# Inverse standard deviation of the three window-phase layer norms moved to ScalarE as exp(-0.5·ln(var + eps)), with explicit activation-table loads

A Trainium2 kernel in raw Bass, reviewed for correctness before it was run.

## The reference

~~~python
import numpy as np
import jax
import jax.numpy as jnp
def _softmax(x, axis=-1):
    return jax.nn.softmax(x, axis=axis)
def _gelu(x):
    return jax.nn.gelu(x, approximate=True)
def _silu(x):
    return jax.nn.silu(x)
def _sigmoid(x):
    return jax.nn.sigmoid(x)
def _layernorm(x, axis=-1, eps=1e-05):
    m = jnp.mean(x, axis=axis, keepdims=True)
    v = jnp.var(x, axis=axis, keepdims=True)
    return (x - m) / jnp.sqrt(v + eps)
def _scatter_add(tgt, idx, src, axis=0):
    return tgt.at[idx].add(src)
def _segment_sum(src, seg, n):
    return jax.ops.segment_sum(src, seg, n)
kernel_name = 'mk_conv_attn_hybrid_d2_conv_nhwc128_r4_942bb1'
def setup_inputs(seed: int=0):
    np.random.seed(seed)
    _w = jnp.asarray
    def _rec_inputs():
        import jax
        import jax.numpy as jnp
        _gk = jax.random.key(seed)
        x = -0.0002091 + 1 * jax.random.normal(jax.random.fold_in(_gk, 1), (16, 56, 56, 32), jnp.float32)
        return x
    x = _rec_inputs()
    def _L0_conv_setup():
        import jax, jax.numpy as jnp
        import numpy as np
        WS = 7
        SHIFT = 3
        NH = 4
        def _rel_index(ws: int) -> np.ndarray:
            coords = np.stack(np.meshgrid(np.arange(ws), np.arange(ws), indexing='ij'), -1).reshape(-1, 2)
            d = coords[:, None, :] - coords[None, :, :]
            idx = (d[..., 0] + ws - 1) * (2 * ws - 1) + d[..., 1] + ws - 1
            return idx.reshape(-1).astype(np.int32)
        def _ln(x, g, b, eps=1e-05):
            m = x.mean(-1, keepdims=True)
            v = ((x - m) ** 2).mean(-1, keepdims=True)
            return (x - m) / jnp.sqrt(v + eps) * g + b
        key = jax.random.key(seed)
        ks = jax.random.split(key, 14)
        B, H, W, C = (16, 56, 56, 32)
        hidden = int(C * 4.0)
        s = 0.02
        return {'x': jax.random.normal(ks[0], (B, H, W, C), jnp.float32), 'norm1_g': jnp.ones((C,), jnp.float32), 'norm1_b': jnp.zeros((C,), jnp.float32), 'qkv_w': jax.random.normal(ks[1], (3 * C, C), jnp.float32) * s, 'qkv_b': jnp.zeros((3 * C,), jnp.float32), 'out_w': jax.random.normal(ks[2], (C, C), jnp.float32) * s, 'out_b': jnp.zeros((C,), jnp.float32), 'pe_table': jax.random.normal(ks[3], (NH, (2 * WS - 1) ** 2), jnp.float32) * s, 'norm2_g': jnp.ones((C,), jnp.float32), 'norm2_b': jnp.zeros((C,), jnp.float32), 'mlp_w1': jax.random.normal(ks[4], (hidden, C), jnp.float32) * s, 'mlp_b1': jnp.zeros((hidden,), jnp.float32), 'mlp_w2': jax.random.normal(ks[5], (C, hidden), jnp.float32) * s, 'mlp_b2': jnp.zeros((C,), jnp.float32)}
    _L0_conv_all = _L0_conv_setup()
    _L0_conv_in = {k: v for k, v in _L0_conv_all.items() if k in ('norm1_g', 'norm1_b', 'qkv_w', 'qkv_b', 'out_w', 'out_b', 'pe_table', 'norm2_g', 'norm2_b', 'mlp_w1', 'mlp_b1', 'mlp_w2', 'mlp_b2')}
    del _L0_conv_all
    def _L1_attn_setup():
        import jax, jax.numpy as jnp
        import numpy as np
        B, S, D = (4, 1024, 32)
        key = jax.random.key(seed)
        ks = jax.random.split(key, 4)
        scale = 1.0 / np.sqrt(D)
        return {'x': jax.random.normal(ks[0], (B, S, D), dtype=jnp.float32), 'Wq': jax.random.normal(ks[1], (D, D), dtype=jnp.float32) * scale, 'bq': jnp.zeros((D,), dtype=jnp.float32), 'Wk': jax.random.normal(ks[2], (D, D), dtype=jnp.float32) * scale, 'bk': jnp.zeros((D,), dtype=jnp.float32), 'Wv': jax.random.normal(ks[3], (D, D), dtype=jnp.float32) * scale, 'bv': jnp.zeros((D,), dtype=jnp.float32)}
    _L1_attn_all = _L1_attn_setup()
    _L1_attn_in = {k: v for k, v in _L1_attn_all.items() if k in ('Wq', 'bq', 'Wk', 'bk', 'Wv', 'bv')}
    del _L1_attn_all
    def _L1_ffn_setup():
        import jax, jax.numpy as jnp
        import numpy as np
        B, S, D, E, H, O, K = (128, 512, 32, 16, 128, 32, 8)
        key = jax.random.key(seed)
        k0, k1, k2, k3 = jax.random.split(key, 4)
        x = jax.random.normal(k0, (B, S, D), dtype=jnp.float32)
        gate_w = jax.random.normal(k1, (E, D), dtype=jnp.float32) * (1.0 / np.sqrt(D))
        gate_b = jnp.zeros((E,), dtype=jnp.float32)
        weight1 = jax.random.uniform(k2, (E, D + 1, H), dtype=jnp.float32, minval=-1.0, maxval=1.0) * (1.0 / np.sqrt(D + 1))
        weight2 = jax.random.uniform(k3, (E, H + 1, O), dtype=jnp.float32, minval=-1.0, maxval=1.0) * (1.0 / np.sqrt(H + 1))
        return {'x': x, 'gate_w': gate_w, 'gate_b': gate_b, 'weight1': weight1, 'weight2': weight2}
    _L1_ffn_all = _L1_ffn_setup()
    _L1_ffn_in = {k: v for k, v in _L1_ffn_all.items() if k in ('gate_w', 'gate_b', 'weight1', 'weight2')}
    del _L1_ffn_all
    return {'x': x, 'L0_conv_norm1_g': _L0_conv_in['norm1_g'], 'L0_conv_norm1_b': _L0_conv_in['norm1_b'], 'L0_conv_qkv_w': _L0_conv_in['qkv_w'], 'L0_conv_qkv_b': _L0_conv_in['qkv_b'], 'L0_conv_out_w': _L0_conv_in['out_w'], 'L0_conv_out_b': _L0_conv_in['out_b'], 'L0_conv_pe_table': _L0_conv_in['pe_table'], 'L0_conv_norm2_g': _L0_conv_in['norm2_g'], 'L0_conv_norm2_b': _L0_conv_in['norm2_b'], 'L0_conv_mlp_w1': _L0_conv_in['mlp_w1'], 'L0_conv_mlp_b1': _L0_conv_in['mlp_b1'], 'L0_conv_mlp_w2': _L0_conv_in['mlp_w2'], 'L0_conv_mlp_b2': _L0_conv_in['mlp_b2'], 'L1_attn_Wq': _L1_attn_in['Wq'], 'L1_attn_bq': _L1_attn_in['bq'], 'L1_attn_Wk': _L1_attn_in['Wk'], 'L1_attn_bk': _L1_attn_in['bk'], 'L1_attn_Wv': _L1_attn_in['Wv'], 'L1_attn_bv': _L1_attn_in['bv'], 'L1_ffn_gate_w': _L1_ffn_in['gate_w'], 'L1_ffn_gate_b': _L1_ffn_in['gate_b'], 'L1_ffn_weight1': _L1_ffn_in['weight1'], 'L1_ffn_weight2': _L1_ffn_in['weight2']}
def reference(x, L0_conv_norm1_g, L0_conv_norm1_b, L0_conv_qkv_w, L0_conv_qkv_b, L0_conv_out_w, L0_conv_out_b, L0_conv_pe_table, L0_conv_norm2_g, L0_conv_norm2_b, L0_conv_mlp_w1, L0_conv_mlp_b1, L0_conv_mlp_w2, L0_conv_mlp_b2, L1_attn_Wq, L1_attn_bq, L1_attn_Wk, L1_attn_bk, L1_attn_Wv, L1_attn_bv, L1_ffn_gate_w, L1_ffn_gate_b, L1_ffn_weight1, L1_ffn_weight2):
    import jax
    import jax.numpy as jnp
    def _L0_conv_ref(x, norm1_g, norm1_b, qkv_w, qkv_b, out_w, out_b, pe_table, norm2_g, norm2_b, mlp_w1, mlp_b1, mlp_w2, mlp_b2):
        import jax, jax.numpy as jnp
        import numpy as np
        WS = 7
        SHIFT = 3
        NH = 4
        def _rel_index(ws: int) -> np.ndarray:
            coords = np.stack(np.meshgrid(np.arange(ws), np.arange(ws), indexing='ij'), -1).reshape(-1, 2)
            d = coords[:, None, :] - coords[None, :, :]
            idx = (d[..., 0] + ws - 1) * (2 * ws - 1) + d[..., 1] + ws - 1
            return idx.reshape(-1).astype(np.int32)
        def _ln(x, g, b, eps=1e-05):
            m = x.mean(-1, keepdims=True)
            v = ((x - m) ** 2).mean(-1, keepdims=True)
            return (x - m) / jnp.sqrt(v + eps) * g + b
        B, H, W, C = x.shape
        nH, nW = (H // WS, W // WS)
        L = WS * WS
        hd = C // NH
        h = _ln(x, norm1_g, norm1_b)
        h = jnp.roll(h, (SHIFT, SHIFT), (1, 2))
        h = h.reshape(B, nH, WS, nW, WS, C).transpose(0, 1, 3, 2, 4, 5).reshape(B * nH * nW, L, C)
        qkv = h @ qkv_w.T + qkv_b
        q, k, v = jnp.split(qkv, 3, axis=-1)
        to_heads = lambda t: t.reshape(-1, L, NH, hd).transpose(0, 2, 1, 3)
        q, k, v = (to_heads(q), to_heads(k), to_heads(v))
        idx = jnp.asarray(_rel_index(WS))
        bias = pe_table[:, idx].reshape(NH, L, L)
        scores = jnp.einsum('nhqd,nhkd->nhqk', q, k) / jnp.sqrt(jnp.float32(hd)) + bias[None]
        attn = jax.nn.softmax(scores, axis=-1)
        o = jnp.einsum('nhqk,nhkd->nhqd', attn, v).transpose(0, 2, 1, 3).reshape(-1, L, C)
        o = o @ out_w.T + out_b
        o = o.reshape(B, nH, nW, WS, WS, C).transpose(0, 1, 3, 2, 4, 5).reshape(B, H, W, C)
        h2 = _ln(o, norm2_g, norm2_b)
        y = jax.nn.gelu(h2 @ mlp_w1.T + mlp_b1, approximate=False) @ mlp_w2.T + mlp_b2
        return y
    def _L1_attn_ref(x, Wq, bq, Wk, bk, Wv, bv):
        import jax, jax.numpy as jnp
        import numpy as np
        B, S, D = (4, 1024, 32)
        q = jnp.einsum('bsd,de->bse', x, Wq) + bq
        k = jnp.einsum('bsd,de->bse', x, Wk) + bk
        v = jnp.einsum('bsd,de->bse', x, Wv) + bv
        d = x.shape[-1]
        scores = jnp.einsum('bqd,bkd->bqk', q, k) / jnp.sqrt(jnp.asarray(d, x.dtype))
        attn = jax.nn.softmax(scores, axis=-1)
        out = jnp.einsum('bqk,bkd->bqd', attn, v)
        return out + x
    def _L1_ffn_ref(x, gate_w, gate_b, weight1, weight2):
        import jax, jax.numpy as jnp
        import numpy as np
        B, S, D, E, H, O, K = (128, 512, 32, 16, 128, 32, 8)
        Bn, Sn, Dn = x.shape
        logits = jnp.einsum('bsd,ed->bse', x, gate_w) + gate_b
        probs = jax.nn.softmax(logits, axis=1)
        vals, idx = jax.lax.top_k(probs.transpose(0, 2, 1), K)
        topv = vals.transpose(0, 2, 1)
        topi = idx.transpose(0, 2, 1)
        flat_idx = topi.reshape(Bn, K * E)
        gathered = jnp.take_along_axis(x, flat_idx[:, :, None], axis=1)
        gathered = gathered.reshape(Bn, K, E, Dn)
        pooled = jnp.einsum('bked,bke->bed', gathered, topv)
        ones = jnp.ones((E, Bn, 1), dtype=x.dtype)
        h = jnp.concatenate([pooled.transpose(1, 0, 2), ones], axis=-1)
        h = jax.nn.gelu(jnp.einsum('ebd,edh->ebh', h, weight1), approximate=False)
        h = jnp.concatenate([h, ones], axis=-1)
        out = jnp.einsum('ebh,eho->ebo', h, weight2)
        out = out.transpose(1, 0, 2)
        weighted = jnp.einsum('beo,bke->bkeo', out, topv).reshape(Bn, K * E, O)
        outputs = jnp.zeros((Bn, Sn, O), dtype=x.dtype)
        outputs = outputs.at[jnp.arange(Bn)[:, None], flat_idx].add(weighted)
        return outputs
    def _gn(v, G=32, eps=1e-05):
        B_, H_, W_, C_ = v.shape
        g = v.reshape(B_, H_, W_, G, C_ // G)
        m = jnp.mean(g, axis=(1, 2, 4), keepdims=True)
        s = jnp.var(g, axis=(1, 2, 4), keepdims=True)
        return ((g - m) / jnp.sqrt(s + eps)).reshape(v.shape)
    def _ln_c(v, eps=1e-06):
        m = jnp.mean(v, axis=-1, keepdims=True)
        s = jnp.var(v, axis=-1, keepdims=True)
        return (v - m) / jnp.sqrt(s + eps)
    def _ln_t(v, eps=1e-05):
        m = jnp.mean(v, axis=-1, keepdims=True)
        s = jnp.var(v, axis=-1, keepdims=True)
        return (v - m) / jnp.sqrt(s + eps)
    def _to_tokens(v):
        B_, H_, W_, C_ = v.shape
        return v.reshape(B_, H_ * W_, C_)
    def _from_tokens(t, like):
        return t.reshape(like.shape)
    x = x + _L0_conv_ref(_gn(x), L0_conv_norm1_g, L0_conv_norm1_b, L0_conv_qkv_w, L0_conv_qkv_b, L0_conv_out_w, L0_conv_out_b, L0_conv_pe_table, L0_conv_norm2_g, L0_conv_norm2_b, L0_conv_mlp_w1, L0_conv_mlp_b1, L0_conv_mlp_w2, L0_conv_mlp_b2)
    t = _to_tokens(x)
    t = t + _L1_attn_ref(_ln_t(t), L1_attn_Wq, L1_attn_bq, L1_attn_Wk, L1_attn_bk, L1_attn_Wv, L1_attn_bv)
    t = t + _L1_ffn_ref(_ln_t(t), L1_ffn_gate_w, L1_ffn_gate_b, L1_ffn_weight1, L1_ffn_weight2)
    x = _from_tokens(t, x)
    return x
_drawn_inputs = setup_inputs
def setup_inputs(seed=0):
    import zlib
    import numpy as np
    out = dict(_drawn_inputs(seed))
    spreads = {'L0_conv_norm1_g': (1.0, 0.6),
     'L0_conv_norm1_b': (0.0, 0.8),
     'L0_conv_qkv_b': (0.0, 0.8),
     'L0_conv_out_b': (0.0, 0.457),
     'L0_conv_norm2_g': (1.0, 0.6),
     'L0_conv_norm2_b': (0.0, 0.8),
     'L0_conv_mlp_b1': (0.0, 0.486),
     'L0_conv_mlp_b2': (0.0, 0.1),
     'L1_attn_bq': (0.0, 0.8),
     'L1_attn_bk': (0.0, 2.0),
     'L1_attn_bv': (0.0, 0.1),
     'L1_ffn_gate_b': (0.0, 0.8)}
    factors = {'L0_conv_qkv_w': 8.0,
     'L0_conv_out_w': 8.0,
     'L0_conv_pe_table': 50.267,
     'L0_conv_mlp_w1': 4.148,
     'L0_conv_mlp_w2': 2.818,
     'L1_ffn_gate_w': 8.0,
     'L1_ffn_weight1': 8.0,
     'L1_ffn_weight2': 8.0}
    for name, (base, spread) in spreads.items():
        noise = np.random.default_rng([zlib.crc32(name.encode()), seed]).standard_normal(out[name].shape)
        drawn = base * np.exp(spread * noise) if base else spread * noise
        out[name] = jnp.asarray(drawn.astype(out[name].dtype))
    for name, factor in factors.items():
        out[name] = (out[name] * factor).astype(out[name].dtype)
    return out
~~~

## The kernel before

This version passed the check below.

Parts that the change does not touch are left out, as marked.

~~~python
from contextlib import ExitStack
import numpy as np
import concourse.bass as bass
from concourse import mybir
F32 = mybir.dt.float32
F16 = mybir.dt.float16
ALU = mybir.AluOpType
ACT = mybir.ActivationFunctionType
AX_X = mybir.AxisListType.X
B, H, W, C = 16, 56, 56, 32
S = H * W
WS, SHIFT, NH = 7, 3, 4
HD = C // NH
HIDDEN = 4 * C
L = WS * WS
GB = 4
G = B // GB
NC = H // WS
CT = WS * W
NU = W // WS // 2
HALO = H + SHIFT
SP = W // 2
PI = S // SP
T = 128
NT = -(-S // T)
TL = S - (NT - 1) * T
KN = 448
NK = S // KN
QC = 4 * T
NQ = -(-S // QC)
E, TOP, EH = 16, 8, 128
DEPTH = 4
LAG = 2
PB = 8
NEG = -3.0e38
VS_REP, VS_FOLD, VS_BV = 1, 5, 6
VS_GN = VS_BV + 2 + 2 * G
VS_STAGE0 = VS_GN + 2
CONST = {}
_at = 0
for _n, _w in (("ident", 128), ("negident", 128), ("center", 128), ("mean", 128), ("vhead", 2 * C), ("blk4", GB),
               ("head4", NH), ("blk8", PB), ("vmix", 128), ("lo_q", 1), ("lo_k", 1), ("one", 8), ("eps", 1)):
    CONST[_n] = (_at, _w)
    _at += _w
NCONST = _at
def shape_constants():
# ... lines 47 to 69 left out
    put("one", 1.0)
    put("eps", 1e-5)
    return c
def conv_attention_moe(nc, a, cst_d, out):
    ctx = ExitStack()
    with ctx:
        ctx.enter_context(nc.allow_non_contiguous_dma("small weights, token rows"))
        def sb(name, shape, dt=F32):
            return ctx.enter_context(nc.sbuf_tensor(name, shape, dt))
        def sem(name):
            return ctx.enter_context(nc.semaphore(name))
        xa_d = nc.dram_tensor("xa_scratch", (B * C, S), F32, kind="Internal").ap()
        res_d = nc.dram_tensor("res_scratch", (B * C, S), F32, kind="Internal").ap()
# ... lines 83 to 111 left out
        ARENA = 21600
# ... lines 113 to 123 left out
        sq = carve(CT)
        sd = carve(3 * CT).rearrange("p (k n) -> p k n", k=3)
        rs = carve(3 * CT).rearrange("p (k n) -> p k n", k=3)
        xn = carve(2 * CT).rearrange("p (i n) -> p i n", i=2)
        xn2 = carve(CT)
# ... lines 129 to 173 left out
        ps = ctx.enter_context(nc.psum_tensor("ps", [128, 8, 512], F32))
        def cv(name, parts=128, at_=0):
            o, w = CONST[name]
            return cst[at_:at_ + parts, o:o + w]
# ... lines 178 to 193 left out
        conv = {n: sem("conv_" + n) for n in (
            "xg", "qz", "kz", "score", "vprod", "bias", "max", "sub", "exp", "sum", "rsum", "prob", "ptrans", "pcopy_a",
            "pcopy_b", "vcopy", "av", "oc", "hid", "gelu", "y", "t1", "rt", "stored")}
        ln = [{n: sem(f"norm{k + 1}_{n}") for n in ("center", "square", "var", "std", "rstd", "norm")} for k in range(3)]
        att = {n: sem("attn_" + n) for n in (
            "load", "prod", "hi", "vprod", "vcopy", "score1", "mxp", "maxall", "mrow", "score2", "exp",
# ... lines 200 to 204 left out
        VB_, PT_, XB, YB, ZB = 2, 3, 5, 6, 7
# ... lines 206 to 225 left out
        NSTEP = len(steps2)
# ... lines 227 to 240 left out
        NV = -(-NT // 7)
        FP = NK * NT
        AHEAD = 5 * NK
        EARLY = 14
# ... lines 245 to 251 left out
        NJ = len(jobs)
# ... lines 253 to 259 left out
        JB = (4, 5, 3, 7)
# ... lines 261 to 268 left out
        SB = 3
# ... lines 270 to 284 left out
        LN_AT = 8
        NX = -(-NT // 4)
# ... lines 287 to 364 left out
        def _(pool):
# ... lines 366 to 387 left out
            def residual(n):
# ... lines 389 to 391 left out
                pool.tensor_tensor(rt[:, :], t1[:, :], xa[:, :], ALU.add).then_inc(conv["rt"], 1)
            def chunk(it, post=True, pre=True):
                for u in range(NU):
                    v = it * NU + u
                    if u + 1 < NU or pre:
                        probabilities(v + 1, u + 1)
                    if u == 0 and post:
                        residual(it - 2)
                    if u + 2 < NU or pre:
# ... lines 401 to 403 left out
            subtract(1, 1)
            chunk(0, post=False)
            chunk(1, post=False)
            chunk(2)
            chunk(3)
            with pool.Fori(0, G * NC // 2 - 3) as i:
                chunk(i * 2 + 4)
                chunk(i * 2 + 5)
            chunk(G * NC - 2)
            chunk(G * NC - 1, pre=False)
            residual(G * NC - 2)
            residual(G * NC - 1)
            def slot(b):
                return 0 if isinstance(b, int) and b == B - 1 else b + 1
            def tokens(b, p, c):
                k, rows = len(chunk_tiles(c)), tile_rows(4 * c)
                i = (NQ * p + c) % 2
                pool.wait_ge(att["o"], b * NQ + c + 1)
                pool.tensor_tensor(tok[0:rows, bass.ds(slot(b), 1), 4 * c:4 * c + k, :].rearrange("p o t c -> p (o t) c"),
                                   oa[0:rows, i, 0:k, :], res[p][0:rows, 4 * c:4 * c + k, :], ALU.add)\
                    .then_inc(att["tok"], 1)
            def normalize_slot(b):
                k = 0 if isinstance(b, int) and b == B else b
                pool.wait_ge(att["ln"], b * 5 + 5)
                pool.tensor_tensor(lnv[:, 4, :], lnv[:, 3, :], half[:, :], ALU.pow).then_inc(s_pow, 1)
                pool.wait_ge(s_pow, b + 1)
                pool.tensor_tensor(xf[:, :, bass.ds(k, 1), :].rearrange("p t o c -> p (t o) c"), lnc[:, :, :],
                                   lnv[:, 4, :].rearrange("p (t o) -> p t o", o=1).broadcast_to([128, NT, C]),
                                   ALU.mult).then_inc(att["xf"], 1)
            def image_steps(b, p, first=False):
                for x in range(NSTEP):
                    for c, late in chunks_at(out_at, x):
                        if not (late and first):
                            tokens(b - late, (p + late) % 2, c)
                    if x == LN_AT + 12:
                        normalize_slot(b)
            image_steps(0, 0, first=True)
            with pool.Fori(0, B // 2 - 1) as i:
                image_steps(i * 2 + 1, 1)
                image_steps(i * 2 + 2, 0)
            image_steps(B - 1, 1)
            for x in range(LAG + 2):
                for c, late in chunks_at(out_at, x):
                    if late:
                        tokens(B - 1, 1, c)
            normalize_slot(B)
        @block.scalar
        def _(act):
            tab = a["L0_conv_pe_table"].rearrange("h (y x) -> h y x", x=2 * WS - 1)
            act.wait_ge(s_clear, 2)
            for hf in range(2):
                for qy in range(WS):
                    for qx in range(WS):
                        p = 64 * hf + WS * qy + qx
                        act.dma_start(relr[p:p + 1, :, :].rearrange("p h (y x) -> p h y x", x=WS),
                                      tab[:, qy:qy + WS, qx:qx + WS].rearrange("h y (o x) -> o h y x", o=1))\
                           .then_inc(s_bias, 16)
            for g in range(G):
                act.wait_ge(s_xin, 16 * (g + 1))
                if g >= 2:
                    act.wait_ge(s_xt, NK * (g - 1))
                act.activation(xin2[:, g % 2], xin.rearrange("p b n c -> p n b c"), ACT.Copy).then_inc(s_xorder, 1)
            act.wait_ge(s_vec, VS_GN)
            act.activation(gn[:, :, 2], gn[:, :, 1], ACT.Sqrt, bias=cv("eps")[:, 0:1]).then_inc(s_gsd, 1)
            def square(n, k, bank, bias=None):
                act.wait_ge(ln[k]["center"], n + 1)
                if bias is None:
                    act.activation(sq[:, :], ps[:, bank, 0:CT], ACT.Square).then_inc(ln[k]["square"], 1)
                else:
                    act.activation(sq[:, :], ps[:, bank, 0:CT], ACT.Square, bias=bias).then_inc(ln[k]["square"], 1)
            def root(n, k):
                act.wait_ge(ln[k]["var"], n + 1)
                act.activation(sd[:, k, :], ps[:, ZB, 0:CT], ACT.Sqrt, bias=cv("eps")[:, 0:1]).then_inc(ln[k]["std"], 1)
            def exponentials(v, u):
                act.wait_ge(conv["sub"], v + 1)
                act.activation(ex[0:113, u % 2, :], sc[0:113, u % 2, :], ACT.Exp).then_inc(conv["exp"], 1)
            def probs_a(v, u):
                act.wait_ge(conv["ptrans"], 2 * v + 1)
                act.activation(pt[:, u % 2, 0:4 * 113].rearrange("p (n q) -> p n q", q=113),
                               ps[:, PT_, :].rearrange("p (n q) -> p n q", q=128)[:, :, 0:113], ACT.Copy)\
                   .then_inc(conv["pcopy_a"], 1)
            def weighted_copy(v, u):
                act.wait_ge(conv["av"], v + 1)
                at_ = 4 * C * 2 + 2 * L * (u % 2)
                act.activation(oc[:, :].rearrange("p (r w c) -> p w r c", r=WS, c=WS)[:, 2 * u:2 * u + 2],
                               ps[:, VB_, at_:at_ + 2 * L].rearrange("p (w r c) -> p w r c", r=WS, c=WS), ACT.Copy)\
                   .then_inc(conv["oc"], 1)
            def queries(n):
                act.wait_ge(conv["qz"], n * 2 + 1)
                for j in range(GB):
                    act.activation(qz[:, j, :], ps[:, YB, 0:CT], ACT.Identity, bias=bv[:, BQM + j:BQM + j + 1],
                                   scale=bv[:, SQM + j:SQM + j + 1])
            def keys(n):
                act.wait_ge(conv["qz"], n * 2 + 2)
                for h in range(NH):
                    last = act.activation(kz[:, h, :], ps[:, ZB, 0:CT], ACT.Identity, bias=bv[:, BKH + h:BKH + h + 1],
                                          scale=cv("head4")[:, h:h + 1])
                last.then_inc(conv["kz"], 1)
            def gelu(n, j):
                act.wait_ge(conv["hid"], n * GB + j + 1)
                act.activation(gh[:, j, :], ps[:, (XB, XB, XB, YB)[j], 0:CT], ACT.Gelu, bias=bv[:, B1:B1 + 1])\
                   .then_inc(conv["gelu"], 1)
            def chunk(it, post=True, pre=True):
                v, n = it * NU, it - 1
                if post:
                    weighted_copy(v - 1, NU - 1)
                    square(n, 1, XB, bv[:, BO:BO + 1])
                probs_a(v, 0)
                exponentials(v + 1, 1)
                if post:
                    root(n, 1)
                if pre:
                    square(it + 1, 0, YB)
                weighted_copy(v, 0)
                if pre:
                    root(it + 1, 0)
                probs_a(v + 1, 1)
                exponentials(v + 2, 2)
                if post:
                    gelu(n, 0)
                weighted_copy(v + 1, 1)
                if post:
                    gelu(n, 1)
                if pre:
                    queries(it + 1)
                probs_a(v + 2, 2)
                if pre:
                    keys(it + 1)
                exponentials(v + 3, 3)
                weighted_copy(v + 2, 2)
                if post:
                    gelu(n, 2)
                    gelu(n, 3)
                    square(n, 2, YB)
                probs_a(v + 3, 3)
                if pre:
                    exponentials(v + 4, 0)
                if post:
                    root(n, 2)
            square(0, 0, YB)
            root(0, 0)
            queries(0)
            keys(0)
            exponentials(0, 0)
            chunk(0, post=False)
            chunk(1)
            with act.Fori(0, G * NC // 2 - 2) as i:
                chunk(i * 2 + 2)
                chunk(i * 2 + 3)
            chunk(G * NC - 2)
            chunk(G * NC - 1, pre=False)
            weighted_copy(G * NC * NU - 1, NU - 1)
            square(G * NC - 1, 1, XB, bv[:, BO:BO + 1])
            root(G * NC - 1, 1)
            for j in range(GB):
                gelu(G * NC - 1, j)
            square(G * NC - 1, 2, YB)
            root(G * NC - 1, 2)
            def split_or_copy(b, kind, n, j):
                bank = JB[j % len(JB)]
                if kind == "proj":
                    act.wait_ge(att["prod"], b * (2 * NK) + n + 1)
                    act.activation(hi[0:96, n % 4, :], ps[0:96, bank, 0:KN], ACT.Copy).then_inc(att["hi"], 1)
                elif kind == "value":
                    p = par(b)
                    act.wait_ge(att["vprod"], b * NV + n + 1)
                    k = min(7, NT - 7 * n)
                    if n == NV - 1:
                        k -= 1
                        act.activation(vf[p][0:TL, NT - 1, :], ps[0:TL, bank, 2 * C * k:2 * C * k + C], ACT.Copy)
                    src = ps[:, bank, 0:2 * C * k].rearrange("p (t n) -> p t n", n=2 * C)
                    act.activation(vf[p][:, 7 * n:7 * n + k, :], src[:, :, 0:C], ACT.Copy).then_inc(att["vcopy"], 1)
            def max_row(b, p, c, w):
                n = chunk_cols(c)
                act.wait_ge(att["mrow"], b * NQ + c + 1)
                act.activation(q2[p][96:97, QC * c:QC * c + n], ps[96:97, w % SB, 0:n], ACT.Copy).then_inc(att["exp"], 1)
            def sums_copy(b, c):
                n = chunk_cols(c)
                act.wait_ge(att["av"], b * NSTEP + last_of[c] + 1)
                act.activation(ua[:, 0:n], ps[:, 6, 0:n], ACT.Copy).then_inc(att["acopy"], 1)
            def image_steps(b, p, first=False, last=False):
                par_of[0] = p
                for x in range(NSTEP):
                    if x >= DEPTH or not first:
                        act.wait_ge(att["av"], b * NSTEP + x - DEPTH + 1)
                    for w_, m, rows, n, _ in units[x]:
                        w = place_of(w_, last)
                        act.wait_ge(att["score2"], b * (NUNIT - NQ) + score_no(w_))
                        act.activation(pk[0:rows, x % DEPTH, QC * m:QC * m + n], ps[0:rows, w % SB, 0:n], ACT.Exp,
                                       scale=float(C) ** -0.5).then_inc(att["exp"], 1)
                    for j, ahead, kind, n in jobs_at(x, last):
                        if kind != "max":
                            split_or_copy(b + ahead, kind, n, j)
                    if x in turn_at and not (last and turn_at[x] == NQ):
                        if turn_at[x] == NQ:
                            max_row(b + 1, 1 - p, 0, row_unit[NQ])
                        else:
                            max_row(b, p, turn_at[x], row_unit[turn_at[x]])
                    for c, late in chunks_at(summed_at, x):
                        if not (late and first):
                            sums_copy(b - late, c)
            par_of = [1]
            def par(b):
                return 1 - par_of[0]
            for j, (kind, n) in enumerate(lead):
                split_or_copy(0, kind, n, j)
            max_row(0, 0, 0, 0)
            image_steps(0, 0, first=True)
            with act.Fori(0, B // 2 - 1) as i:
                image_steps(i * 2 + 1, 1)
                image_steps(i * 2 + 2, 0)
            image_steps(B - 1, 1, last=True)
            for x in range(LAG + 1):
                for c, late in chunks_at(summed_at, x):
                    if late:
                        sums_copy(B - 1, c)
            for h in range(B // PB):
                for gg in range(2):
                    for n in range(1, NX, 2):
                        act.wait_ge(moe["xft"], NX * (2 * h + gg) + n + 1)
                        act.activation(xft[:, QC * n:QC * n + chunk_cols(n)], ps[:, n, 0:chunk_cols(n)], ACT.Copy)\
                           .then_inc(moe["xftc_a"], 1)
                    for n in range(NK):
                        act.wait_ge(moe["logit"], NK * (2 * h + gg) + n + 1)
                        act.activation(lg[64 * gg:64 * gg + 64, KN * n:KN * n + KN], ps[64 * gg:64 * gg + 64, 7, 0:KN],
                                       ACT.Identity, bias=gateb[64 * gg:64 * gg + 64, 0:1]).then_inc(moe["logitc"], 1)
                act.wait_ge(moe["top"], 2 * h + 2)
                act.activation(pe_[:, :], lg[:, :], ACT.Exp, bias=st[:, 0:1], accum_out=st[:, 1:2]).then_inc(moe["exp"], 1)
                for n in range(1, NX, 2):
                    act.wait_ge(moe["mt"], NX * h + n + 1)
# ... lines 634 to 639 left out
        def _(dve):
# ... lines 641 to 661 left out
            def mask(name, n):
                return cv(name).rearrange("p (j o) -> p j o", o=1).broadcast_to([128, GB, n])
            for i in range(3):
                dve.tensor_tensor(wbd[:, i, :].rearrange("p (j c) -> p j c", j=GB), bcast(wrep[:, i, :], GB), mask("blk4", C),
# ... lines 666 to 669 left out
            for j in range(GB):
                dve.tensor_scalar(w1f[:, j, :], w1t[:, :], pv[:, G2:G2 + 1], cv("blk4")[:, j:j + 1], ALU.mult, ALU.mult)
            dve.tensor_copy(wva[0:C, 0:C - 1], cv("ident", C)[:, 0:C - 1])
            step(dve.tensor_copy(wva[64:96, C:2 * C], cv("ident", 32, 64)[:, 64:96]))
            wo = wp[:, 256:384].rearrange("p (j c) -> p j c", j=GB)
            dve.tensor_reduce(wsum[:, :], wo, AX_X, ALU.add)
# ... lines 676 to 684 left out
            dve.tensor_scalar(bv[:, 16:17], ps[:, 4, 0:1], pv[:, QB:QB + 1], float(HD) ** -0.5, ALU.add, ALU.mult)
            dve.tensor_scalar(bv[:, SQM:SQM + GB], cv("blk4"), float(HD) ** -0.5, None, ALU.mult)
            dve.tensor_scalar(bv[:, BK:BK + 1], ps[:, 4, 1:2], pv[:, KB:KB + 1], None, ALU.add)
            dve.tensor_scalar(bv[:, B1:B1 + 1], ps[:, 5, 0:1], pv[:, M1B:M1B + 1], None, ALU.add)
            step(dve.tensor_scalar(bv[:, BV:BV + 1], ps[:, 4, 2:3], pv[:, VB:VB + 1], None, ALU.add))
            assert steps[0] == VS_BV
            dve.tensor_scalar(bv[:, BQM:BQM + GB], cv("blk4"), bv[:, 16:17], None, ALU.mult)
            dve.tensor_scalar(bv[:, BKH:BKH + NH], cv("head4"), bv[:, BK:BK + 1], None, ALU.mult)
            dve.wait_ge(s_wb, 2)
            dve.tensor_copy(wvo[:, :], ps[:, 5, 8:9 + C])
            step(dve.tensor_copy(bv[:, BO:BO + 1], ps[:, 4, 3:4]))
            dve.wait_ge(s_bias, 16 * 2 * L)
            step(dve.tensor_copy(relb[:, :, :], relr[:, :, ::-1]))
            for g in range(G):
                img = ximg[:, g * HALO:(g + 1) * HALO, :].rearrange("p r c -> p (r c)")
                for n in range(NK):
                    dve.wait_ge(s_xt, NK * g + n + 1)
                    dve.tensor_copy(img[:, SHIFT * W:].rearrange("p (q j) -> p j q", j=SP)[:, 4 * n:4 * n + 4, :],
                                    ps[:, n, 0:KN].rearrange("p (j q) -> p j q", j=4)).then_inc(s_xe, 1)
                dve.wait_ge(s_xe, NK * (g + 1))
                dve.tensor_copy(img[:, 0:SHIFT * W], img[:, H * W:HALO * W])
                for c in range(NC):
                    last = dve.bn_stats(bns[:, c, :], img[:, SHIFT * W + CT * c:SHIFT * W + CT * (c + 1)])
                step(last)
                step(dve.bn_aggr(gn[:, g, 0:2], bns[:, :, :].rearrange("p c s -> p (c s)")))
            assert steps[0] == VS_GN
            dve.wait_ge(s_gsd, 1)
            step(dve.reciprocal(gn[:, :, 3], gn[:, :, 2]))
            dve.memset(pr[:, :, :], 0.0)
            step(dve.memset(ps[:, 0:VB_ + 1, :], 0.0))
            assert steps[0] == VS_STAGE0
            def place(n):
                return n // NC, n % NC
            def group_norm(n):
                g, c = place(n)
                mean = gn[:, bass.ds(g, 1), 0]
                rstd = gn[:, bass.ds(g, 1), 3]
                xg3 = xg[:, :].rearrange("p (r c) -> p r c", c=W)
                src = image(g, c * WS, WS)
                dve.tensor_scalar(xg3[:, :, SHIFT:W], src[:, :, 0:W - SHIFT], mean, rstd, ALU.subtract, ALU.mult)
                dve.tensor_scalar(xg3[:, :, 0:SHIFT], src[:, :, W - SHIFT:W], mean, rstd, ALU.subtract, ALU.mult)\
                   .then_inc(conv["xg"], 1)
            def bias_and_max(v, u):
                i = u % 2
                dve.wait_ge(conv["score"], v + 1)
                dve.tensor_tensor(sc[0:113, i, :].rearrange("p (b j n) -> p b j n", b=2, j=2),
                                  ps[0:113, 0:2, 0:2 * NH * L].rearrange("p b (j n) -> p b j n", j=2),
                                  relb[0:113, :, :].rearrange("p (b j h) k -> p b j (h k)", b=1, j=1)
                                  .broadcast_to([113, 2, 2, NH * L]), ALU.add).then_inc(conv["bias"], 1)
                dve.wait_ge(conv["bias"], v + 1)
                dve.tensor_reduce(mx[0:113, i, :], sc[0:113, i, :].rearrange("p (m k) -> p m k", k=L), AX_X, ALU.max)\
                   .then_inc(conv["max"], 1)
            def sums(v, u):
                i = u % 2
                dve.wait_ge(conv["exp"], v + 1)
                dve.tensor_reduce(mx[0:113, 2 + i, :], ex[0:113, i, :].rearrange("p (m k) -> p m k", k=L), AX_X, ALU.add)\
                   .then_inc(conv["sum"], 1)
                dve.wait_ge(conv["sum"], v + 1)
                dve.reciprocal(mx[0:113, 2 + i, :], mx[0:113, 2 + i, :]).then_inc(conv["rsum"], 1)
            def probs_b(v, u):
                dve.wait_ge(conv["ptrans"], 2 * v + 2)
                dve.tensor_copy(pt[:, u % 2, 4 * 113:8 * 113].rearrange("p (n q) -> p n q", q=113),
                                ps[:, PT_ + 1, :].rearrange("p (n q) -> p n q", q=128)[:, :, 0:113])\
                   .then_inc(conv["pcopy_b"], 1)
            def values_copy(v, u):
                dve.wait_ge(conv["vprod"], v + 1)
                dve.tensor_tensor(vs[0:113, u % 2, :].rearrange("p (m a c) -> p m a c", a=2, c=C),
                                  ps[0:113, VB_, 0:2 * GB * C].rearrange("p (m a c) -> p m a c", a=1, c=C)
                                  .broadcast_to([113, 2 * GB, 2, C]),
                                  cv("vhead", 113).rearrange("p (m a c) -> p m a c", m=1, a=2)
                                  .broadcast_to([113, 2 * GB, 2, C]), ALU.mult).then_inc(conv["vcopy"], 1)
            def normalize(n, k, bank, dst):
                dve.wait_ge(ln[k]["std"], n + 1)
                dve.reciprocal(rs[:, k, :], sd[:, k, :]).then_inc(ln[k]["rstd"], 1)
                dve.wait_ge(ln[k]["rstd"], n + 1)
                src = ps[:, bank, 0:CT]
                if k == 0:
                    def rows(v):
                        return v.rearrange("p (r w c) -> p r w c", r=WS, c=WS)
                    last = dve.tensor_tensor(dst.rearrange("p (w r c) -> p r w c", r=WS, c=WS), rows(src),
                                             rows(rs[:, k, :]), ALU.mult)
                elif k == 1:
                    last = dve.scalar_tensor_tensor(dst, src, bv[:, BO:BO + 1], rs[:, k, :], ALU.add, ALU.mult)
                else:
                    last = dve.tensor_tensor(dst, src, rs[:, k, :], ALU.mult)
                last.then_inc(ln[k]["norm"], 1)
            def attention_norm(n):
                if not (isinstance(n, int) and n == 0):
                    dve.wait_ge(conv["stored"], n * 32)
                normalize(n, 2, YB, xa[:, :])
            def skip_connection(n):
                g, c = place(n)
                if not (isinstance(n, int) and n == 0):
                    dve.wait_ge(conv["rt"], n)
                dve.wait_ge(conv["y"], n + 1)
                dve.scalar_tensor_tensor(t1[:, :], ps[:, ZB, 0:CT], pv[:, M2B:M2B + 1],
                                         image(g, c * WS + SHIFT, WS).rearrange("p r c -> p (r c)"), ALU.add, ALU.add)\
                   .then_inc(conv["t1"], 1)
            def chunk(it, p, post=True, pre=True, norm=True):
                v, n = it * NU, it - 1
                values_copy(v + 1, 1)
                if pre:
                    group_norm(it + 1)
                if norm:
                    attention_norm(it - 2)
                probs_b(v, 0)
                sums(v + 1, 1)
                bias_and_max(v + 2, 2)
                if post:
                    normalize(n, 1, XB, xn2[:, :])
                values_copy(v + 2, 2)
                probs_b(v + 1, 1)
                if pre:
                    normalize(it + 1, 0, YB, xn[:, 1 - p, :])
                sums(v + 2, 2)
                bias_and_max(v + 3, 3)
                values_copy(v + 3, 3)
                probs_b(v + 2, 2)
                sums(v + 3, 3)
                if pre:
                    bias_and_max(v + 4, 0)
                if post:
                    skip_connection(n)
                if pre:
                    values_copy(v + 4, 0)
                probs_b(v + 3, 3)
                if pre:
                    sums(v + 4, 0)
                    bias_and_max(v + 5, 1)
            group_norm(0)
            normalize(0, 0, YB, xn[:, 0, :])
            bias_and_max(0, 0)
            values_copy(0, 0)
            sums(0, 0)
            bias_and_max(1, 1)
            chunk(0, 0, post=False, norm=False)
            chunk(1, 1, norm=False)
            chunk(2, 0)
            chunk(3, 1)
# ... lines 824 to 840 left out
            def consume(b, p, kind, n, j, done):
                bank = JB[j % len(JB)]
                if kind == "proj":
                    dst, m = (q2[p], "lo_q") if n < NK else (k2[p], "lo_k")
                    cols = slice(KN * (n % NK), KN * (n % NK) + KN)
                    dve.wait_ge(att["hi"], b * (2 * NK) + n + 1)
                    dve.scalar_tensor_tensor(dst[0:96, cols], hi[0:96, n % 4, :], cv(m, 96), ps[0:96, bank, 0:KN],
                                             ALU.mult, ALU.add).then_inc(att["ring"], 1)
                elif kind == "value":
# ... lines 850 to 869 left out
            def weighted(b, p, c):
# ... lines 871 to 874 left out
                if not (isinstance(b, int) and b == 0 and c < 2):
                    dve.wait_ge(att["tok"], b * NQ + c - 1)
                dve.reciprocal(rden[0:rows, 0:k], o4[:, :, C]).then_inc(att["rden"], 1)
                dve.wait_ge(att["rden"], b * NQ + c + 1)
                rd = rden[0:rows, 0:k].rearrange("p (t o) -> p t o", o=1).broadcast_to([rows, k, C])
# ... lines 880 to 934 left out
            for h in range(B // PB):
# ... lines 936 to 946 left out
                dve.wait_ge(moe["exp"], h + 1)
                mwait(dve.reciprocal(st[:, 2:3], st[:, 1:2]))
                mwait(dve.scalar_tensor_tensor(mk[:, :], pe_[:, :], st[:, 2:3], mk[:, :], ALU.mult, ALU.mult))
                for n in range(0, NX, 2):
# ... lines 951 to 964 left out
                dve.tensor_tensor(bdo[:, :].rearrange("p (b c) -> p b c", b=PB), bcast(ps[:, 2, 0:C], PB),
                                  cv("blk8").rearrange("p (b o) -> p b o", o=1).broadcast_to([128, PB, C]), ALU.mult)\
                   .then_inc(moe["bdo"], 1)
                for t in range(NT):
# ... lines 969 to 974 left out
        def _(pe):
            def ident(n):
                return cv("ident", n)[:, 0:n]
            pe.wait_ge(s_cst, 16)
            pe.wait_ge(s_vec, VS_REP)
# ... lines 980 to 988 left out
            pe.wait_ge(s_vec, VS_BV)
            pe.matmul(ps[:, 5, 8:9 + C], cv("vmix", C + 1), wvb[:, :], start=True, stop=True)
            pe.matmul(ps[:, 4, 3:4], wp[:, 256:384], bv[:, BV:BV + 1], start=True, stop=False)
            pe.matmul(ps[:, 4, 3:4], cv("center"), pv[:, OB:OB + 1], start=False, stop=True).then_inc(s_wb, 1)
            pe.wait_ge(s_vec, VS_BV + 1)
            for g in range(G):
# ... lines 995 to 1004 left out
            def variance(n, k):
                pe.wait_ge(ln[k]["square"], n + 1)
                pe.matmul(ps[:, ZB, 0:CT], cv("mean"), sq[:, :], start=True, stop=True).then_inc(ln[k]["var"], 1)
            def scores(v, u):
                if not (isinstance(v, int) and v == 0):
                    pe.wait_ge(conv["bias"], v)
                for hf in range(2):
                    w = slice(L * (2 * u + hf), L * (2 * u + hf + 1))
# ... lines 1013 to 1062 left out
            def mlp_out(n):
                for j in range(GB):
                    pe.wait_ge(conv["gelu"], n * GB + j + 1)
                    last = pe.matmul(ps[C * j:C * (j + 1), ZB, 0:CT], w2t[:, :], gh[:, j, :], start=True, stop=True)
                last.then_inc(conv["y"], 1)
            def center_window(n):
                pe.wait_ge(conv["xg"], n + 1)
                pe.matmul(ps[:, YB, 0:CT], cv("center"), xg[:, :], start=True, stop=True).then_inc(ln[0]["center"], 1)
            def center_sum(n):
                pe.wait_ge(conv["t1"], n + 1)
                pe.matmul(ps[:, YB, 0:CT], cv("center"), t1[:, :], start=True, stop=True).then_inc(ln[2]["center"], 1)
            def project(n, p):
                pe.wait_ge(ln[0]["norm"], n + 1)
                pe.matmul(ps[:, YB, 0:CT], wp[:, 0:128], xn[:, p, :], start=True, stop=True).then_inc(conv["qz"], 1)
                pe.matmul(ps[:, ZB, 0:CT], wp[:, 128:256], xn[:, p, :], start=True, stop=True).then_inc(conv["qz"], 1)
            def chunk(it, p, post=True, pre=True, norm=True):
                v, n = it * NU, it - 1
                if post:
                    out_projection(n)
                values(v + 1, 1, p)
                transposes(v, 0)
                if post:
                    if norm:
                        pe.wait_ge(ln[2]["std"], n)
                    variance(n, 1)
                scores(v + 2, 2)
# ... lines 1089 to 1093 left out
                if pre:
                    if post:
                        pe.wait_ge(ln[1]["std"], n + 1)
                    variance(it + 1, 0)
                values(v + 2, 2, p)
                transposes(v + 1, 1)
                if post:
                    hidden(n, 0)
                scores(v + 3, 3)
                weighted_values(v + 1, 1, 1)
                if pre:
                    project(it + 1, 1 - p)
                if post:
                    hidden(n, 1)
                values(v + 3, 3, p)
                transposes(v + 2, 2)
                weighted_values(v + 2, 2, 1)
                if post:
                    hidden(n, 2)
                if pre:
                    pe.wait_ge(conv["kz"], it + 2)
                    scores(v + 4, 0)
                elif norm:
                    pe.wait_ge(ln[2]["norm"], n)
                if post:
                    hidden(n, 3)
                    mlp_out(n)
                if pre:
                    values(v + 4, 0, 1 - p)
                if post:
                    center_sum(n)
                transposes(v + 3, 3)
                if post:
                    variance(n, 2)
                if pre:
# ... lines 1129 to 1136 left out
            scores(1, 1)
            chunk(0, 0, post=False, norm=False)
            chunk(1, 1, norm=False)
            with pe.Fori(0, G * NC // 2 - 2) as i:
# ... lines 1141 to 1145 left out
            out_projection(n)
            pe.wait_ge(ln[2]["std"], n)
            variance(n, 1)
            for j in range(GB):
# ... lines 1150 to 1177 left out
            def max_row(b, p, c, w, done=0):
# ... lines 1179 to 1181 left out
                for t in chunk_tiles(c):
                    rows, i = tile_rows(t), t % 4
                    at_ = 4 * ((NQ * p + c) % 2) + i
                    last = pe.matmul(ps[96:97, w % SB, T * i:T * i + rows], mq[:, at_:at_ + 1], cv("negident")[:, 0:rows],
                                     start=True, stop=True)
                last.then_inc(att["mrow"], 1)
# ... lines 1188 to 1272 left out
            for h in range(B // PB):
# ... lines 1274 to 1316 left out
                for e in range(E):
                    o = ps[0:C, 1, PB * e:PB * (e + 1)]
                    pe.matmul(o, w2e[:, e, :], eh[:, PB * e:PB * (e + 1)], start=True, stop=False)
                    last = pe.matmul(o, w2b[:, e, :], cv("one", 1), start=False, stop=True)
                last.then_inc(moe["out"], 1)
                pe.wait_ge(moe["outc"], h + 1)
# ... lines 1323 to 1330 left out
_INS = ["x", "L0_conv_norm1_g", "L0_conv_norm1_b", "L0_conv_qkv_w", "L0_conv_qkv_b", "L0_conv_out_w", "L0_conv_out_b",
# ... lines 1332 to 1334 left out
def kernel(**inputs):
# ... lines 1336 to 1339 left out
    for name in _INS:
        v = np.ascontiguousarray(inputs[name])
        arrays[f"in_{name}"] = v
        args[name] = nc.dram_tensor(f"in_{name}", v.shape, mybir.dt.from_np(v.dtype), kind="ExternalInput").ap()
    arrays["constants"] = shape_constants()
    cst = nc.dram_tensor("constants", (128, NCONST), F32, kind="ExternalInput").ap()
    out = nc.dram_tensor("result", (B, H, W, C), F32, kind="ExternalOutput").ap()
# ... lines 1347 to 1350 left out
~~~

## The change

The window phase took each norm's square root on ScalarE and its reciprocal on VectorE, so ScalarE kept switching between the tables for Sqrt, Exp and Gelu. The change computes 1/sqrt(var + eps) wholly on ScalarE as Ln followed by Exp with scale -0.5. One table set holds both functions, and the softmax exponentials use it too. Explicit loads of that set stand after each Gelu group and before the first norm, and VectorE drops one reciprocal per norm and chunk.

~~~diff
--- before.py
+++ after.py
@@ -472,9 +472,13 @@
                 else:
                     act.activation(sq[:, :], ps[:, bank, 0:CT], ACT.Square, bias=bias).then_inc(ln[k]["square"], 1)
             def root(n, k):
                 act.wait_ge(ln[k]["var"], n + 1)
-                act.activation(sd[:, k, :], ps[:, ZB, 0:CT], ACT.Sqrt, bias=cv("eps")[:, 0:1]).then_inc(ln[k]["std"], 1)
+                act.activation(sd[:, k, :], ps[:, ZB, 0:CT], ACT.Ln, bias=cv("eps")[:, 0:1]).then_inc(ln[k]["std"], 1)
+                act.wait_ge(ln[k]["std"], n + 1)
+                act.activation(rs[:, k, :], sd[:, k, :], ACT.Exp, scale=-0.5).then_inc(ln[k]["rstd"], 1)
+            def log_and_exp():
+                act.preload_act_table_set("natural_log_exp_and_others")
             def exponentials(v, u):
                 act.wait_ge(conv["sub"], v + 1)
                 act.activation(ex[0:113, u % 2, :], sc[0:113, u % 2, :], ACT.Exp).then_inc(conv["exp"], 1)
             def probs_a(v, u):
@@ -528,19 +532,23 @@
                     queries(it + 1)
                 probs_a(v + 2, 2)
                 if pre:
                     keys(it + 1)
+                if post:
+                    log_and_exp()
                 exponentials(v + 3, 3)
                 weighted_copy(v + 2, 2)
                 if post:
                     gelu(n, 2)
                     gelu(n, 3)
+                    log_and_exp()
                     square(n, 2, YB)
                 probs_a(v + 3, 3)
                 if pre:
                     exponentials(v + 4, 0)
                 if post:
                     root(n, 2)
+            log_and_exp()
             square(0, 0, YB)
             root(0, 0)
             queries(0)
             keys(0)
@@ -556,8 +564,9 @@
             square(G * NC - 1, 1, XB, bv[:, BO:BO + 1])
             root(G * NC - 1, 1)
             for j in range(GB):
                 gelu(G * NC - 1, j)
+            log_and_exp()
             square(G * NC - 1, 2, YB)
             root(G * NC - 1, 2)
             def split_or_copy(b, kind, n, j):
                 bank = JB[j % len(JB)]
@@ -753,10 +762,8 @@
                                   .broadcast_to([113, 2 * GB, 2, C]),
                                   cv("vhead", 113).rearrange("p (m a c) -> p m a c", m=1, a=2)
                                   .broadcast_to([113, 2 * GB, 2, C]), ALU.mult).then_inc(conv["vcopy"], 1)
             def normalize(n, k, bank, dst):
-                dve.wait_ge(ln[k]["std"], n + 1)
-                dve.reciprocal(rs[:, k, :], sd[:, k, :]).then_inc(ln[k]["rstd"], 1)
                 dve.wait_ge(ln[k]["rstd"], n + 1)
                 src = ps[:, bank, 0:CT]
                 if k == 0:
                     def rows(v):
~~~

## The check

The check is the build for the chip, then a run in the instruction-level simulator with its race detector on. The run must end, and the outputs must be finite and agree with the reference within bounds. The ways it can end:

A. it passes
B. a data race: two accesses to the same memory (SBUF, PSUM or DRAM) that nothing orders, a PSUM bank conflict among them
C. a semaphore race: a wait that different increments can meet, or an increment or clear that is not ordered with a wait and can change what the wait sees
D. deadlock or hang: instructions wait on each other for ever, whether the build finds the cycle, the simulator stops, or the run times out
E. NaN or inf turns up in an output or on the way
F. wrong values: finite, but they differ from the reference by more than the check allows
G. a read of memory that was never written or still holds another tile's data, or an access out of bounds
H. the build refuses the kernel: no space, an operand or instruction that the hardware rules do not allow, or a check of the builder such as low-precision accumulation
I. the chip stops the program with an error

## The review, before the run

The shapes are G*NC = 32 chunks, NU = 4 and CT = 392. One norm result fits a 512-word PSUM bank, and `sd` and `rs` each hold three separate planes.

**Ownership of `rs`.** VectorE used to write and read it. Now ScalarE writes it in `root` and VectorE reads it in `normalize`. Read after write is held by `dve.wait_ge(ln[k]["rstd"], n + 1)`, which the Exp increments. Write after read is the new risk: the Exp for n+1 must not overtake VectorE's read for n.
- k=0: PE's `project` waits on `ln[0]["norm"]` for n before it issues `center_window` for n+1. The chain center, square, var then carries that to `root(n+1, 0)`.
- k=1: `root(n+1, 1)` needs the next `out_projection` and `variance`. Both follow PE's `hidden` matmuls of n, which consume the normalized `xn2`. The wait inside `hidden` is not shown, but the change does not touch it.
- k=2: `center_sum(n+1)` waits on `conv["t1"]` ≥ n+2. That increment comes from `skip_connection(n+1)`, which VectorE issues after `attention_norm(n)` in the same chunk. The tail must keep this order too, because YB is reused.

**`sd`.** It is now local to ScalarE. The Ln-to-Exp dependency has its own wait, `act.wait_ge(ln[k]["std"], n + 1)`. The Trainium skill's VectorE page shows that program order alone does not make such a read safe. The next Ln into the same plane comes a chunk later, behind the chain above.

**Bank ZB.** PE still waits on `ln[2]["std"]` and `ln[1]["std"]` before it reuses ZB. `std` still fires when the only instruction that reads the variance (now Ln) completes. The Exp touches only SBUF. `project` is covered through `norm`, which now follows `rstd`, which follows Ln.

**Counts.** k=0 runs once before the chunks and in chunks 0..30, giving 32. k=1 and k=2 run in chunks 1..31 and the tail, also 32. `std` and `rstd` each rise once per run, both from ScalarE alone, so no other increment can meet a wait.

**Deadlock.** ScalarE gains only a wait on its own earlier instruction. VectorE swaps one ScalarE signal for a slightly later one. No new edge from VectorE or PE back to ScalarE appears.

**Lost self-wait.** VectorE's old wait on its own reciprocal also fenced its earlier work. No shown consumer relied on it: `bias_and_max` and `sums` have their own waits, and `bv` and `gn` pass through `step(...)`. `xn`, `xn2` and `xa` go to other engines behind semaphores.

**Arena overlays.** The first write of `rs` follows `group_norm(0)` through PE, as the write of `sd` already did. The last Exp precedes VectorE's last `normalize`, so whatever was safe after that still is.

**Tables.** The skill's ScalarE page says `natural_log_exp_and_others` holds both exp and ln, and that cheap functions are in every set. The loads stand after Gelu 0/1 and Gelu 2/3. Before the first of them only Identity and Copy run, so Exp meets the right set. The loop body starts and ends in the same set. A badly placed load should cost time, since the back end loads what an activation needs.

**Numerics.** The variance is a mean of squares, so the Ln input is at least about 1e-5 and its log about -11.5. An fp32 rounding there is under 5e-7, halved to about 2.4e-7 relative in `rs`. Table error in Exp, up to 165 ULP, is about 1e-5 to 2e-5. The sensitive consumer is the top-8 choice. With 256 lists and rank gaps averaging a few tenths in logits, the tightest gap is around 1e-3, so a flip is unlikely.

**Operands.** The fp32 `[128, 1]` bias and immediate scale have forms already used in this kernel.

The least trust goes to `act.preload_act_table_set("natural_log_exp_and_others")`. No shown line of the old kernel uses this call, so its existence, argument and use inside `Fori` rest on the builder.

A 86%, B 2%, C 1%, D 1%, E 1%, F 3%, G 0.5%, H 5%, I 0.5%.

Forecast: A.

## The result

The version passed the check.

## Which parts matter

Each of these was run through the same check:

- the change without its part at lines 532 to 532 (from `exponentials(v + 3, 3)`) of the kernel before: passed the check
- the change without its part at lines 757 to 758 (from `dve.wait_ge(ln[k]["std"], n + 1)`) of the kernel before: failed with a data race ("RaceCondition: Single-core race (core 0) / WRITE(arena) without proper synchronization with prior op WRITE(arena) which is DVE instruction #112, but this WRITE is only synchronized with DVE instructions through #111. / Prior Instruction I-4395 : DVE Reciprocal wait:S[norm1_std]>=1 out=[dt.float32@arena_set+1960:[[21600, 128], [1, 392]]] in=[dt.float32@arena_set+784:[[21600, 128], [1, 392]]]  update:S[norm1_rstd]++1")

## Why

**One writer for `rs`.** The change takes `dve.reciprocal(rs[:, k, :], sd[:, k, :])` off VectorE and lets ScalarE write `rs` in `root`. VectorE now only reads it, behind `dve.wait_ge(ln[k]["rstd"], n + 1)`, and `rstd` has one incrementer, the Exp.

The run that kept the two old VectorE lines decides how much this matters. It failed with a data race on the arena. The prior write is the VectorE Reciprocal with output at offset 1960 and input at 784. The difference is 1176 = 3 × 392, the three planes of `sd`, so output and input are the same plane of `rs` and of `sd`. The wait `S[norm1_std]>=1` names k = 0 and its first run, so the instruction belongs to `normalize(0, 0, ...)` and the plane is 0. The later write, by the code the Exp, was ordered only through VectorE instruction #111, and the Reciprocal is #112. After the Ln's increment, nothing ordered Reciprocal and Exp against each other.

By the code, that variant would also raise `rstd` twice per norm from two engines, so a wait could be met by the wrong one. The run stopped at the race and does not show this.

**Ln to Exp on ScalarE.** `act.wait_ge(ln[k]["std"], n + 1)` stands between the write of `sd` and its read. Putting the `std` increment on the Exp instead would make the Exp wait for its own increment (not run).

**Bank ZB.** PE's waits on `std` before it reuses ZB still hold, because Ln reads the variance in `ps[:, ZB, 0:CT]` and carries the `std` increment. The Exp reads only SBUF.

**Reuse of `rs` one chunk later.** For k = 2, `root(n, 2)` depends on `variance(n, 2)`, that on `square(n, 2, YB)`, that on `center_sum(n)`, and that on `conv["t1"]` at n + 1. For n up to 30, `skip_connection(n)` raises `t1` in VectorE's chunk n + 1, after `attention_norm(n - 1)` has read the plane. For k = 0, `center_window(n)` waits on `conv["xg"]` at n + 1, which `group_norm(n)` raises, and VectorE's `chunk` issues `group_norm(n)` after the `normalize(n - 1, 0, ...)` of the chunk before. The bodies of `out_projection` and `hidden`, and VectorE's loop and tail after `chunk(3, 1)`, are among the lines left out, so for k = 1 and for the tail the race detector's pass is the evidence.

**Counts.** G × NC = 32. Norm 0 runs once before the chunks and in chunks 0 to 30. Norms 1 and 2 run in chunks 1 to 31 and once in the tail. Each `std` and each `rstd` therefore ends at 32, as the waits ask.

**Tables.** The version without the load before `exponentials(v + 3, 3)` also passed, so that load is not needed for this check. This does not tell whether the build placed a load itself or whether the simulator ignores which set is active. The other `log_and_exp()` calls were not run without.

**Numerics.** The variance is a mean of squares and `eps` is 1e-5, so the Ln input is positive. `scale=-0.5` gives the inverse root. The pass shows that the error stayed within the bounds, not by what margin.

## On a chip

The Trainium skill's page "ScalarE: Activation LUTs" says that a function missing from the active set gives a wrong, smooth result without a fault, that the back end normally places the needed loads, and that Exp was measured up to 165 ULP off for inputs in [1, 2). Nothing shown says whether the simulator models table contents or table error. Correct table placement and the accuracy of Ln followed by Exp, including its effect on the top-8 choice, are therefore open for a chip run.

## The review in hindsight

The forecast was right. The step that decided it was to treat the change as a change of owner: "VectorE used to write and read it. Now ScalarE writes it in `root` and VectorE reads it in `normalize`." From there the review looked for what keeps the next Exp behind VectorE's last read, plane by plane. The run with the old VectorE lines kept shows that a second writer of this buffer races; it does not test the reuse of a plane one chunk later.

The least trusted place, `preload_act_table_set`, was a fair choice, since no shown line of the old kernel uses it. The pass shows that the builder accepts the call, inside `Fori` as well. The remark that a badly placed load should only cost time agrees with the run that dropped one load, although that run covers a single load site, measured no time, and may rest on a simulator that ignores the active set.

One small flaw is that for k = 0 the review states that `project` comes before the next `center_window` without a line and without marking the call as unseen, as it did for `hidden`; the wait of `center_window` on `conv["xg"]` carries the needed order in the printed code. The top-8 estimate is reasonable, but no run measured it.

## What to carry to other kernels

When a computation moves to another engine, list every buffer that changes its writer and make sure the old write is gone. In the run that kept both, the old Reciprocal and the new Exp raced on the same bytes. Then check that each semaphore still fires when the same resource is released: `std` stayed on the instruction that reads the PSUM variance, and `rstd` moved with the write of `rs`. Do not take a simulator pass as proof that explicit table loads are needed or well placed, since one of them could be dropped without changing the verdict.
